# A change to a kernel

A Trainium2 kernel in raw Bass. Each change is traced through the code before it is run; then its result is given, and at the end why.

## The inputs

The reference program's inputs, by name, type and shape:

~~~text
x: float32 [3125, 160]
src: int32 [103125]
dst: int32 [103125]
edge_attr_4: float32 [103125, 4]
edge_attr_64: float32 [103125, 64]
node_vec1: float32 [3125, 1]
L0_gnn_lin1_ws: float32 [64, 64]
L0_gnn_lin1_wv: float32 [32, 32]
L0_gnn_fc_w1: float32 [64, 64]
L0_gnn_fc_w2: float32 [64, 224]
L0_gnn_sc_ws: float32 [64, 96]
L0_gnn_sc_wv: float32 [32, 32]
L0_gnn_lin2_ws: float32 [96, 96]
L0_gnn_lin2_wv: float32 [128, 32]
L1_gnn_W1: float32 [64, 64]
L1_gnn_W2: float32 [32, 64]
L1_gnn_W3: float32 [64, 32]
L1_gnn_W4: float32 [32, 32]
L1_gnn_W5: float32 [32, 32]
L1_gnn_Ws: float32 [64, 64]
L1_gnn_Wv: float32 [32, 32]
~~~

## The kernel

This version passes the check below. Parts that the changes do not touch are left out, as marked.

~~~python
import numpy as np
from contextlib import ExitStack
import concourse.bass as bass
from concourse import mybir
F32 = mybir.dt.float32
I32 = mybir.dt.int32
ALU = mybir.AluOpType
ACT = mybir.ActivationFunctionType
AXX = mybir.AxisListType.X
RMAX = bass.bass_isa.ReduceOp.max
P = 128
N = 3125
E = 103125
NT = -(-N // P)
NPAD = NT * P
S_CH, V_CH = 64, 32
VC = 3 * V_CH
D = S_CH + VC
W_N = 2 * S_CH + 3 * V_CH
S_OUT = 96
PRE = S_OUT + VC
TILES = 7
CHUNKS = ((0, 4), (4, 7))
GROUP = TILES * P
UNROLL = 4
GROUPS = -(-E // GROUP)
ITERS = GROUPS // UNROLL
assert GROUPS == ITERS * UNROLL
E_PAD = GROUPS * GROUP
REAL = -(-E // P) - (GROUPS - 1) * TILES
# ... lines 31 to 33 left out
PAIR = UNROLL // HALVES
WIN = 32
ACC_W = NPAD + WIN
# ... lines 37 to 41 left out
SUM_N = (D, D)
PLANES = tuple(n // WIN for n in SUM_N)
S_ALL, V_ALL = S_OUT + S_CH, 2 * VC
assert S_OUT == VC
ROWS = (S_OUT, D // 2)
# ... lines 47 to 55 stand in the diff
assert LEAD == PERIOD - 1
ROW_TILES = (1, 2)
PARTS = (48, 48, 32)
SHARES = ((0, 12, 12, 12) + (12,) * 4 + (12, 12, 12, 8), (12,) * 8 + (12, 12, 8, 0))
AT_ONCE = 8
assert all(sum(n) == P for n in (PARTS, *SHARES))
LOAD_CHECK = "a transfer with a computed address is checked against the table's end"
def build(nc, x, node_vec, src_idx, src_rows0, src_rows1, src_by_row, node_id, dst_idx, edge_sh, edge_feat, ident, iota, lin_sc, lin_sc_scale,
          fc1, fc2, big0, big0_scale, l1_pair, l1_pair_scale, l1_out, l1_out_scale, out):
    table = [nc.dram_tensor(f"node_table_{l}", (NPAD, D), F32, kind="Internal").ap() for l in range(2)]
# ... lines 66 to 69 left out
    with ctx:
        def sb(name, shape, dt=F32):
            return ctx.enter_context(nc.sbuf_tensor(name, shape, dt))
        def ps(name, shape):
# ... lines 74 to 82 stand in the diff
        a_col = sb("a_col", [P, NT])
        src = sb("src", [P, GROUPS * TILES], I32)
        dst = sb("dst", [P, GROUPS * TILES], I32)
        rel = sb("rel", [P, GROUPS * TILES])
        sh = sb("sh", [P, GROUPS * TILES, 4])
        feat = sb("feat", [P, HALVES, PAIR * HID])
        first = sb("first", [P, GROUPS])
        least = sb("least", [P, 2, GROUPS])
        both = sb("both", [P, 2, GROUPS])
        span = sb("span", [1, GROUPS])
        place = sb("place", [1, GROUPS])
        place_i = sb("place_i", [1, GROUPS], I32)
        turns_f = sb("turns_f", [1, 1])
        turns_i = sb("turns_i", [1, 3], I32)
        zero = sb("zero", [P, 1])
        pool_sb = sb("pool_sb", [P, 2])
        eps_col = sb("eps_col", [P, 1])
        warm = sb("warm", [P, 1])
        ident_sb = sb("ident_sb", [P, P])
# ... lines 102 to 108 stand in the diff
        wout_k = sb("wout_k", [P, 2, D])
        pair = sb("pair", [P, 2 * PLANES[1], P])
        pair_k = sb("pair_k", [P, 2 * PLANES[1], P])
# ... lines 112 to 114 left out
        big1_sb = sb("big1_sb", [P, PLANES[1], D])
        stats = sb("stats", [P, NT, 6])
        mean_var = sb("mean_var", [P, NT, 2])
        rstd = sb("rstd", [P, NT])
        shift = sb("shift", [P, NT])
        sig = sb("sig", [P, 4, S_OUT])
        val = sb("val", [P, 4, D])
        g = sb("g", [P, UNROLL * TILES + 2, D])
        sel = sb("sel", [P, 2, TILES, 4 * WIN])
        turned_all = sb("turned", [P, UNROLL, PLANES[0], WIN])
        lin_sb = sb("lin_sb", [S_OUT, 2, UNROLL * WIN])
# ... lines 126 to 133 stand in the diff
        hid_ps = ps("hid_ps", [P, HID])
        sums = ps("sums", [P, 2, 512])
        mixed = ps("mixed", [P, 512])
        hot = mixed[:, 0:TILES * WIN].rearrange("p (t n) -> p t n", n=WIN)
        steps = mixed[:, TILES * WIN:(TILES + 1) * WIN]
        wanted = mixed[:, 512 - P:512]
        BANKS = 4
        CHUNK_N = [slice(c, min(c + 512, NPAD)) for c in range(0, NPAD, 512)]
        batches = [range(b, b + BATCH) for b in range(0, NT, BATCH)]
        x_in = [sem(f"x_in{b}") for b in range(len(batches))]
# ... lines 144 to 169 left out
        rows_out = sem("rows_out")
# ... lines 171 to 185 left out
        stats1_step = sem("stats1_step")
        var1_step = sem("var1_step")
        root1_done = sem("root1_done")
# ... lines 189 to 194 stand in the diff
        comp_done = sem("comp_done")
        comp_copied = sem("comp_copied")
        node1_done = sem("node1_done")
# ... lines 198 to 208 stand in the diff
            for t in tiles:
                last = nc.vector.bn_stats(stats[:, t, :], X[:, t, :])
            last.then_inc(stats_done, 1)
            dve.wait_ge(stats_done, n + 1)
            for t in tiles:
                last = nc.vector.bn_aggr(mean_var[:, t, :], stats[:, t, :])
            last.then_inc(var_done, 1)
        def root(act, tiles, n, var_done, root_done):
            at = slice(tiles[0], tiles[-1] + 1)
            act.wait_ge(var_done, n + 1)
            nc.scalar.activation(rstd[:, at], mean_var[:, at, 1], ACT.Sqrt, bias=eps_col[:, 0:1]).then_inc(root_done, 1)
        def invert(dve, tiles, n, root_done, half_done, ready):
            at = slice(tiles[0], tiles[-1] + 1)
            dve.wait_ge(root_done, n + 1)
            nc.vector.reciprocal(rstd[:, at], rstd[:, at]).then_inc(half_done, 1)
            dve.wait_ge(half_done, n + 1)
            nc.vector.scalar_tensor_tensor(out=shift[:, at], in0=mean_var[:, at, 0], scalar=-1.0, in1=rstd[:, at],
                                           op0=ALU.mult, op1=ALU.mult).then_inc(ready, 1)
        def normalise(t, ready):
            nc.scalar.activation(H[:, t, :], X[:, t, :], ACT.Relu, scale=rstd[:, t:t + 1], bias=shift[:, t:t + 1]).then_inc(ready, 1)
# ... lines 229 to 235 left out
        def sync_head(sp):
            sp.dma_start(X[:, 0:BATCH, :], x_v[:, 0:BATCH, :]).then_inc(x_in[0], 16)
            sp.dma_start(dst[:], dst_idx).then_inc(dst_in, 16)
            for b, tiles in enumerate(batches[1:], 1):
                sp.dma_start(X[:, tiles[0]:tiles[-1] + 1, :], x_v[:, tiles[0]:tiles[-1] + 1, :]).then_inc(x_in[b], 16)
# ... lines 241 to 247 left out
            for b, tiles in enumerate(batches):
                at = slice(tiles[0], tiles[-1] + 1)
                sp.wait_ge(rows_ready, tiles[-1] + 1)
                sp.dma_start(table_v[0][:, at, :], H[:, at, :]).then_inc(rows_out, 16)
# ... lines 252 to 259 left out
        def gpsimd_head(pool):
            nc.gpsimd.memset(acc0[:, :, NPAD:ACC_W], 0.0).then_inc(pad_clear, 1)
# ... lines 262 to 294 left out
        def vector_head(dve):
            then = Steps(dve, setup_step)
            by_group = dst[:].rearrange("p (g t) -> p g t", t=TILES)
            def rows(tiles):
                for t in tiles:
                    dve.wait_ge(lin_done, t + 1)
                    nc.vector.tensor_scalar(H[:, t, :], banks[:, t % BANKS, 0:D], a_col[:, t:t + 1], None,
                                            ALU.mult).then_inc(rows_ready, 1)
# ... lines 303 to 310 left out
            nc.vector.tensor_tensor(lin[:], lin[:], lin_k[:], ALU.mult).then_inc(lin_ready, 1)
# ... lines 312 to 338 left out
            nc.vector.tensor_scalar(turns_i[:, 2:3], turns_i[:, 1:2], 1.0, None, ALU.add).then_inc(turns_set, 1)
# ... lines 340 to 345 left out
        def windows(then):
            wide = [P, GROUPS, TILES]
# ... lines 348 to 352 left out
        def vector_self(dve):
            for j, at in enumerate(CHUNK_N):
                dve.wait_ge(sc_done[1], j + 1)
                nc.vector.tensor_copy(acc0[:, 1, at], sums[0:S_OUT, 1, 0:at.stop - at.start]).then_inc(sc_ready[1], 1)
            dve.wait_ge(big0_in, 32)
            nc.vector.tensor_tensor(big0_sb[:], big0_sb[:], big0_k, ALU.mult).then_inc(big0_ready, 1)
# ... lines 359 to 361 left out
        def scalar_self(act):
            for j, at in enumerate(CHUNK_N):
                act.wait_ge(sc_done[0], j + 1)
                nc.scalar.activation(acc0[:, 0, at], sums[0:S_OUT, 0, 0:at.stop - at.start], ACT.Copy).then_inc(sc_ready[0], 1)
            act.wait_ge(sc_done[1], len(CHUNK_N))
            nc.scalar.activation(acc[1][:, 0, :], zero[0:ROWS[1], :].to_broadcast([ROWS[1], ACC_W]), ACT.Copy).then_inc(acc1_clear, 1)
# ... lines 368 to 376 left out
        def tensor_head(pe):
            pe.wait_ge(lin_ready, 1)
            for t in range(NT + 1):
                if t < NT:
# ... lines 381 to 384 left out
                    nc.tensor.transpose(sums[:, t % 2, P:2 * P], H[:, t, D - P:D], ident_sb[:]).then_inc(hT_turned, 1)
                if t >= 1:
# ... lines 387 to 390 left out
                    for c, (of, cols) in enumerate(((slice(S_OUT, S_ALL), slice(0, S_CH)),
                                                    (slice(S_ALL, S_ALL + VC), slice(S_CH, D)))):
                        last = nc.tensor.matmul(banks[:, u % BANKS, cols], hT[:, c, u * P:(u + 1) * P], lin[:, of],
                                                start=True, stop=True)
                    last.then_inc(lin_done, 1)
            pe.wait_ge(turns_set, 1)
            pe.wait_ge(rows_ready, NT)
# ... lines 398 to 400 left out
        def edge_layer(layer):
            L = f"l{layer}_"
            own_weights = layer == 0
# ... lines 404 to 407 left out
            gathered = [sem(L + f"gathered{u}") for u in range(UNROLL)]
# ... lines 409 to 421 left out
            named_read = sem(L + "named_read")
            row_landed = [sem(L + f"row_landed{i}") for i in range(2)]
# ... lines 424 to 437 stand in the diff
            def passes(eng):
                total = eng.value_load(turns_i[0:1, 2:3], min_val=1, max_val=-(-N // WIN))
                return eng.Fori(0, total)
            def pass_over(eng, r):
                end = eng.snap(GROUPS * r + GROUPS)
                eng.wait_ge(acc_done, end)
                eng.sem_inc(pass_left, 1)
            def stages(eng, r, stage, last):
                q = eng.snap(ITERS * r)
                e = eng.snap(PERIODS * r + 0) - 1
                for it in range(LEAD):
                    f = eng.snap(q + it)
                    for o in range(UNROLL):
                        stage(f, it, o, UNROLL * it + o, it - LEAD, e, -1)
                with eng.Fori(0, PERIODS - 1) as k:
                    e = eng.snap(PERIODS * r + k)
                    for p in range(PERIOD):
                        it = eng.snap(PERIOD * k + (LEAD + p))
                        f = eng.snap(q + it)
# ... lines 457 to 469 left out
            def by_row_at(p, u, j):
                return j == TILES - 1 and u == UNROLL - 1 and 0 <= p < ROW_TILES[layer]
            def load_by_row(eng, i, k):
                eng.dma_start(by_row[i][:], src_by_row[bass.ds((PERIODS + 1) * i + k, 1), :]).then_inc(by_row_in[layer][i], 16)
            def fetch_rows(eng, which, i, a, b):
                to = slot(i, UNROLL - 1, TILES - 1)
                for c in range(a, b, AT_ONCE):
# ... lines 477 to 479 left out
                    for k, node in zip(range(c, d), nodes):
                        eng.dma_start(g[k:k + 1, to, :], table[layer][bass.ds(node, 1), :]).then_inc(row_landed[i], 16)
            def begin_rows(eng, i, f, e, again):
                if again:
                    eng.wait_ge(prod_done if own_weights else agg_done, eng.snap((2 if own_weights else 1) * UNROLL * f))
                eng.wait_ge(by_row_in[layer][i], eng.snap(16 * e + 16))
                eng.sem_inc(pass_left, 1)
            def sync(sp):
                if not own_weights:
                    load_named(sp, layer, 0)
# ... lines 490 to 496 stand in the diff
                        sync_turn(sp, sp.snap(q + part), part, part, e, 0)
                    with sp.Fori(1, PERIODS) as k:
                        e = sp.snap(PERIODS * r + k)
                        for part in range(PERIOD):
                            it = sp.snap(PERIOD * k + part)
# ... lines 502 to 508 stand in the diff
                    end = sp.snap(16 * f + 32)
                    if own_weights:
                        for h in range(HALVES):
                            sp.wait_ge(feat_in[h], end)
                    sp.wait_ge(named_in[layer], end)
                    rows_end(sp, 0, r)
            def rows_end(eng, i, r):
                eng.wait_ge(by_row_in[layer][i], eng.snap(16 * PERIODS * r + 16 * (PERIODS + 1)))
                eng.sem_inc(pass_left, 1)
            def sync_turn(sp, f, it, part, e, k):
                a, b = sum(PARTS[:part]), sum(PARTS[:part + 1])
                some = a + (b - a) // 4
# ... lines 521 to 527 stand in the diff
                if part == PERIOD - 1:
                    load_by_row(sp, 0, k + 1)
            def more_feat(sp, f, it, h):
                if own_weights:
                    used = sp.snap(UNROLL * f + (h + 1) * PAIR)
                    sp.wait_ge(hid_done, used)
                    if isinstance(it, int):
# ... lines 535 to 542 stand in the diff
                def gather(f, it, u):
                    if it:
                        used = pool.snap((2 if own_weights else 1) * (UNROLL * f + (u + 1 - UNROLL)))
# ... lines 546 to 561 stand in the diff
                        for u in range(UNROLL):
                            gather(f, it, u)
                    if own_weights:
                        nc.gpsimd.tensor_tensor(pool_sb[:, 1:2], pool_sb[:, 0:1], pool_sb[:, 0:1], ALU.add)
                    pass_over(pool, r)
            def scalar(act):
                def silu(f, o, s):
                    act.wait_ge(hid_done, UNROLL * f + (o + 1))
                    if s is None or s >= 2:
                        act.wait_ge(w_done, 2 * UNROLL * f + (2 * o - 2))
                    nc.scalar.activation(hid[:, o % 2, :], hid_ps[:], ACT.Silu,
                                         scale=float(S_CH) ** -0.5).then_inc(silu_done, 1)
# ... lines 574 to 582 stand in the diff
                            act.wait_ge(prod_done, 2 * UNROLL * f + 2 * free)
                        else:
                            act.wait_ge(agg_done, UNROLL * f + free)
                    nc.scalar.activation(g[:, slot(-1, u, TILES - 1), :], found_at[:, i, 0:D], ACT.Copy).then_inc(found_copied, 1)
                def row_part(f, it, o, s, p, e, k):
                    if ROW_TILES[layer] < 2 or o >= UNROLL or p < -1 or (p == PERIOD - 1 and s is not None):
                        return
                    part = (p + 1) % PERIOD
                    tile = e if part else e + 1
                    n = part * UNROLL + o
                    shares = SHARES[layer]
                    a, b = sum(shares[:n]), sum(shares[:n + 1])
# ... lines 595 to 598 left out
                        load_by_row(act, 1, k + 1)
                def stage(f, it, o, s, p, e, k):
                    if own_weights:
# ... lines 602 to 614 stand in the diff
                        if s is None or s + 1 < GROUPS:
                            silu(f, o + 1, None if s is None else s + 1)
                    if o % UNROLL == own_weights and (s is None or s >= UNROLL):
                        copy(f, 1 if o >= UNROLL else 0)
                    row_part(f, it, o, s, p, e, k)
                if ROW_TILES[layer] == 2:
                    load_by_row(act, 1, 0)
                with passes(act) as r:
                    stages(act, r, stage, GROUPS + 2)
                    if ROW_TILES[layer] == 2:
                        rows_end(act, 1, r)
            def vector(dve):
                def select(f, it, o, s):
                    if s is None or s >= 2:
# ... lines 629 to 631 left out
                    n = tiles_of(s)
                    at = bass.ds(UNROLL * TILES * it + TILES * o, n)
                    nc.vector.tensor_tensor(hot[:, 0:n, :], steps.unsqueeze(1).to_broadcast([P, n, WIN]),
                                            rel[:, at].unsqueeze(2).to_broadcast([P, n, WIN]),
                                            ALU.is_equal).then_inc(hot_done, 1)
                    dve.wait_ge(hot_done, UNROLL * f + (o + 1))
                    nc.vector.tensor_tensor(sel[:, o % 2, 0:n, :].rearrange("p t (k n) -> p t k n", k=4),
# ... lines 639 to 665 stand in the diff
                    b = min(b, tiles_of(s))
                    n = b - a
                    w = w_ps[:, h, 0:n, :]
# ... lines 669 to 674 left out
                    def scalars(at, h):
                        return nc.vector.tensor_tensor(blocks(at), w[:, :, h * S_CH:(h + 1) * S_CH].rearrange("p t (m c) -> p t m c", m=2),
                                                       rows[:, :, 0:S_CH].rearrange("p t (m c) -> p t m c", m=2), ALU.mult)
                    def vectors(at, j, i):
                        m = len(at)
                        nc.vector.tensor_tensor(
                            blocks(at),
                            w[:, :, 2 * S_CH + j * V_CH:2 * S_CH + (j + 1) * V_CH].unsqueeze(2).to_broadcast([P, n, m, V_CH]),
# ... lines 683 to 690 left out
                    scalars(AT_W2, 1).then_inc(prod_done, 1 if tiles_of(s) == TILES else 2)
# ... lines 692 to 697 left out
                def accumulate(f, it, some, end):
                    at = it if end else it - 1
                    bases = [dve.value_load(place_i[0:1, bass.ds(UNROLL * at + o, 1)], min_val=0, max_val=NPAD) for o in some]
                    for o, base in zip(some, bases):
# ... lines 702 to 705 left out
                        to = acc[layer][:, :, bass.ds(base, WIN)]
                        nc.vector.tensor_tensor(to, to, lin_out[:, :, o * WIN:(o + 1) * WIN], ALU.add).then_inc(acc_done, 1)
# ... lines 708 to 724 stand in the diff
                    if s is None or 1 <= s <= GROUPS:
                        turn(f, o - 1, None if s is None else s - 1)
# ... lines 727 to 729 left out
                    elif o >= 2 and (s is None or s >= UNROLL):
                        accumulate(f, it, range(2 * (o - 2), 2 * (o - 2) + 2), 0)
                with passes(dve) as r:
                    stages(dve, r, stage, GROUPS + 2)
# ... lines 734 to 737 left out
            def tensor(pe):
# ... lines 739 to 746 left out
                def edge_weights(f, o, h, s):
                    if h == 0:
                        pe.wait_ge(silu_done, UNROLL * f + (o + 1))
                    if s is None or s >= 1:
                        pe.wait_ge(prod_done, 2 * UNROLL * f + (2 * o + h - 1))
                    a, b = CHUNKS[h]
                    for j in range(2):
                        for part, k in ((TOP, 0), (LOW, 1)):
                            if 2 * h + j < len(part) and part[2 * h + j] < tiles_of(s):
                                at = slice(k * S_CH, (k + 1) * S_CH)
                                last = nc.tensor.matmul(w_ps[:, h, part[2 * h + j] - a, 0:W_N],
                                                        hid[at, o % 2, (2 * h + j) * P:(2 * h + j + 1) * P], fc2_sb[at, :],
                                                        tile_position=(k * S_CH, 0), start=True, stop=True)
                    last.then_inc(w_done, 1 if tiles_of(s) == TILES else 2)
                def aggregate(f, o, s, p, e):
                    n = tiles_of(s)
# ... lines 763 to 780 stand in the diff
                        if own_weights:
                            for k in range(4):
                                c, step = PLANE_AT[k]
                                at = slice(k * WIN, (k + 1) * WIN)
                                row = prod[:, o % 2, j, c * WIN:c * WIN + step * width]
                                row = row.rearrange("p (m s n) -> p m s n", s=step, n=WIN)[:, :, 0, :]
                                last = nc.tensor.matmul(sums[at, o % 2, 0:width].rearrange("p (m n) -> p m n", n=WIN),
                                                        sel[:, o % 2, j, at], row,
                                                        tile_position=(0, k * WIN), **first_last)
                        else:
# ... lines 791 to 802 stand in the diff
                    pe.wait_ge(turn_done, UNROLL * f + UNROLL * end)
                    for r in range(2):
                        of = PLANES_OF[layer][r]
                        for m in of:
                            last = nc.tensor.matmul(lin_ps[:, r, :].rearrange("p (u n) -> p u n", n=WIN),
                                                    big[:, m, r * rows_of:(r + 1) * rows_of], turned_all[:, :, m, :],
                                                    start=(m == of[0]), stop=(m == of[-1]))
                    last.then_inc(lin2_done, 1)
                def stage(f, it, o, s, p, e, k):
# ... lines 812 to 822 stand in the diff
                        if s is None or s < GROUPS:
                            edge_weights(f, o, 0, s)
                            if tiles_of(s) == TILES:
                                edge_weights(f, o, 1, s)
                        if s is None or s + 1 < GROUPS:
                            hidden(f, o + 1, None if s is None else s + 1)
                        if s == UNROLL - 1:
                            pe.wait_ge(big0_ready, 1)
                        if s is None or 1 <= s <= GROUPS:
                            aggregate(f, o - 1, before, p, e)
                    else:
                        if s is None or s < GROUPS:
                            aggregate(f, o, s, p, e)
                    if o % UNROLL == own_weights and (s is None or s >= UNROLL):
                        lin2(f, 1 if o >= UNROLL else 0)
                with passes(pe) as r:
                    stages(pe, r, stage, GROUPS + 2)
# ... lines 840 to 843 left out
        def tensor_mid(pe):
            for t in range(NT):
                if t >= BANKS:
                    pe.wait_ge(val_ready, t - BANKS + 1)
                for r in range(2):
                    last = nc.tensor.transpose(banks[:, t % BANKS, r * S_OUT:(r + 1) * S_OUT], acc0[:, r, t * P:(t + 1) * P],
                                               ident_sb[0:S_OUT, 0:S_OUT])
                last.then_inc(node0_done, 1)
            pe.wait_ge(val_ready, NT)
            pe.wait_ge(weights_ready, 1)
            for m in range(PLANES[1]):
                if m >= BANKS:
                    pe.wait_ge(comp_copied, m - BANKS + 1)
                for c in range(2):
                    last = nc.tensor.matmul(banks[:, m % BANKS, 0:D], pair[:, 2 * m + c, :], wout[:, c, :],
                                            start=(c == 0), stop=(c == 1))
                last.then_inc(comp_done, 1)
            pe.wait_ge(comp_copied, PLANES[1])
        def scalar_mid(act):
            def gate(t):
                act.wait_ge(node0_done, t + 1)
                if t >= BANKS:
# ... lines 866 to 890 stand in the diff
        def vector_mid(dve):
            n = 0
            for t in range(NT + 2):
                if t < NT:
# ... lines 895 to 899 left out
                    nc.vector.scalar_tensor_tensor(out=val[:, t % BANKS, 0:S_CH], in0=pre[:, 0:S_CH],
                                                   scalar=a_col[:, t:t + 1], in1=sig[:, t % BANKS, 0:S_CH],
                                                   op0=ALU.mult, op1=ALU.mult)
                    nc.vector.scalar_tensor_tensor(
                        out=val[:, t % BANKS, S_CH:D].rearrange("p (c i) -> p c i", i=3),
                        in0=pre[:, S_OUT:PRE].rearrange("p (c i) -> p c i", i=3), scalar=a_col[:, t:t + 1],
                        in1=sig[:, t % BANKS, S_CH:S_OUT].unsqueeze(2).to_broadcast([P, V_CH, 3]),
                        op0=ALU.mult, op1=ALU.mult).then_inc(val_ready, 1)
                u = t - 2
                if u >= 0:
                    dve.wait_ge(x_ready, u + 1)
                    last = nc.vector.bn_stats(stats[:, u, :], X[:, u, :])
                    if u == parts[n][-1]:
                        last.then_inc(stats1_step, 1)
                        dve.wait_ge(stats1_step, n + 1)
                        for v in parts[n]:
# ... lines 916 to 941 stand in the diff
                if b >= BANKS:
                    pe.wait_ge(y_ready, b - BANKS + 1)
                for t in tiles:
                    for r in range(2):
                        c = (t - tiles[0]) * D + r * ROWS[1]
                        last = nc.tensor.transpose(banks[:, b % BANKS, c:c + ROWS[1]], acc[1][:, r, t * P:(t + 1) * P],
                                                   ident_sb[0:ROWS[1], 0:ROWS[1]])
                last.then_inc(node1_done, 1)
        def vector_tail(dve):
            dve.wait_ge(added, 1)
            for b, tiles in enumerate(thirds):
                at = slice(tiles[0], tiles[-1] + 1)
                dve.wait_ge(node1_done, b + 1)
                got = banks[:, b % BANKS, 0:len(tiles) * D].rearrange("p (t c) -> p t c", c=D)
                nc.vector.scalar_tensor_tensor(out=X[:, at, :], in0=got, scalar=0.0, in1=X[:, at, :],
                                               op0=ALU.max, op1=ALU.add).then_inc(y_ready, 1)
        def store(eng, half):
            for b, tiles in enumerate(thirds):
                if b % 2 == half:
                    at = slice(tiles[0], tiles[-1] + 1)
                    eng.wait_ge(y_ready, b + 1)
                    eng.dma_start(out_v[:, at, :], X[:, at, :]).then_inc(y_out, 16)
        first_layer, second_layer = edge_layer(0), edge_layer(1)
        with nc.Block() as block:
# ... lines 966 to 974 left out
            def _(pool):
                gpsimd_head(pool)
                pool.wait_ge(src_in, 16)
                pool.sem_inc(src_seen, 1)
# ... lines 979 to 1005 left out
def _layer0_planes(ws, wv, sign):
    full = np.zeros((4, BLOCKS, WIN, PRE), np.float32)
    def put(k, at, half, to, weights):
        full[k, at[half], :, to] = weights
# ... lines 1010 to 1012 left out
    for i in range(3):
        a, b, own = (i + 1) % 3, (i + 2) % 3, slice(S_OUT + i, PRE, 3)
# ... lines 1015 to 1048 left out
    to = np.zeros((P, S_ALL + V_ALL), np.float32)
# ... lines 1050 to 1067 left out
def kernel(x, src, dst, edge_attr_4, edge_attr_64, node_vec1, L0_gnn_lin1_ws, L0_gnn_lin1_wv, L0_gnn_fc_w1,
# ... lines 1069 to 1073 left out
    def pad(v, n, mode="constant"):
# ... lines 1075 to 1078 left out
    by_tile = pad(edge_attr_64, E_PAD).reshape(GROUPS, TILES, P, S_CH).transpose(0, 3, 1, 2)
    feat = np.zeros((GROUPS, 2, S_CH, len(TOP), P), np.float32)
    feat[:, 0] = by_tile[:, :, TOP]
    feat[:, 1, :, 0:len(LOW)] = by_tile[:, :, LOW]
    feat = feat.reshape(GROUPS // PAIR, PAIR, P, HID).transpose(0, 2, 1, 3).reshape(GROUPS // PAIR, P, PAIR * HID)
# ... lines 1084 to 1087 left out
    fc1 = np.zeros((P, P), np.float32)
    fc2 = np.zeros((P, W_N), np.float32)
# ... lines 1090 to 1093 left out
    k_v = 64.0 ** -0.5 * 16.0 ** -0.5 * 128.0 ** -0.5
    ks = np.concatenate([_ones(k_s, 64, 96), _ones(k_s * 3.0 ** -0.5, 32, 96)])
    kv = np.concatenate([_ones(k_v, 96, 32), _ones(k_v * 2.0 ** -0.5, 32, 32)])
# ... lines 1097 to 1103 stand in the diff
        "x": pad(x, NPAD),
        "node_vec": np.ascontiguousarray(pad(node_vec1, NPAD).reshape(NT, P).T),
        "src_idx": by_edge(e_src),
        "src_rows0": picked_rows(0),
        "src_rows1": picked_rows(1),
        "src_by_row": np.ascontiguousarray(by_row),
        "node_id": np.arange(NPAD, dtype=np.float32).reshape(NT, P).T.copy(),
        "dst_idx": by_edge(e_dst),
        "edge_sh": by_edge(e_sh),
        "edge_feat": np.ascontiguousarray(feat),
        "ident": np.eye(P, dtype=np.float32),
        "iota": np.tile(np.arange(WIN, dtype=np.float32), (P, 1)),
# ... lines 1116 to 1134 left out
~~~

## The check

Each version is built for the chip and then run in the instruction-level simulator with its race detector on. The run must end, and the outputs must be finite and agree with the reference within bounds. A version can fail by a data race, a semaphore race, a deadlock, NaN or inf, wrong values, a read of memory that it has not written, or a refusal by the build. The simulator fills memory that was never written with NaN and refuses most reads of bytes that still belong to an earlier tile. The race detector takes semaphore waits and drains, with what follows from them, as order. Queue order serves between TensorE's matmuls and transposes, except in the row-tile case below; on another engine it does not order a compute instruction's write after an earlier compute instruction's read, whatever the distance. It also counts as data races, when nothing orders them, two engines on one PSUM bank and 32-partition quadrant, reads included; two matmuls from different row tiles of one tiling mode into one bank and quadrant; and two Pool instructions in which different Q7 cores both read or both write the same 16 partitions, the cores being counted from each operand's start partition. A wait on an engine's compute instruction covers its earlier compute instructions. Most reads of SBUF or PSUM bytes last written under another tensor's name are refused, padding included.

## Change 1, to the kernel above

~~~diff
--- before.py
+++ after.py
@@ -47,9 +47,13 @@
 PLANES_OF = (((1, 3, 4), tuple(range(PLANES[0]))), (tuple(range(PLANES[1])),) * 2)
 BATCH = 5
 ROOT_AT = (4, 10, 14)
-ROOTS = (0, 11, 21, NT)
+ROOTS = (0, 18, NT)
+BY_ACT = 11
+PIECES = (0, 6, BY_ACT, 18, NT)
 THIRD = 3
 PICKED = ((2,), (0, 2))
+MORE_AT = ((), (0,))
+PICK_ROWS = ((2,), (0, 1, 2))
 PERIOD = 3
 LEAD = ITERS % PERIOD
 PERIODS = ITERS // PERIOD
@@ -74,9 +78,10 @@
             return ctx.enter_context(nc.psum_tensor(name, shape, F32))
         def sem(name):
             return ctx.enter_context(nc.semaphore(name))
-        acc0 = sb("acc0", [ROWS[0], 2, ACC_W])
+        acc0_all = sb("acc0", [P, 2, ACC_W])
+        acc0 = acc0_all[0:ROWS[0], :, :]
         acc1 = sb("acc1", [P, 2, ACC_W])
-        acc = (acc0[:], acc1[0:ROWS[1], :, :])
+        acc = (acc0, acc1[0:ROWS[1], :, :])
         hT = acc1[:, :, 0:NPAD]
         X = sb("X", [P, NT, D])
         H = sb("H", [P, NT, D])
@@ -102,7 +107,7 @@
         iota_sb = sb("iota_sb", [P, WIN])
         node_id_sb = sb("node_id_sb", [P, NT])
         by_row = [sb(f"by_row{i}", [1, P], I32) for i in range(2)]
-        named = sb("named", [P, max(map(len, PICKED)), P], I32)
+        named = sb("named", [P, max(map(len, PICK_ROWS)), P], I32)
         lin = sb("lin", [P, S_ALL + V_ALL])
         lin_k = sb("lin_k", [P, S_ALL + V_ALL])
         wout = sb("wout", [P, 2, D])
@@ -126,8 +131,9 @@
         work = sb("work", [P, 2 * HID + 2 * TILES * MSG])
         hid = work[:, 0:2 * HID].rearrange("p (b c) -> p b c", b=2)
         prod = work[:, 2 * HID:].rearrange("p (b t c) -> p b t c", b=2, t=TILES)
-        match = (acc1[:, 1:2, 0:NPAD].rearrange("p b (t e) -> p b t e", e=P),
-                 work[:, 0:2 * NPAD].rearrange("p (b t e) -> p b t e", b=2, e=P))
+        by_tile = lambda row: row.rearrange("p (t e) -> p t e", e=P)
+        match = ((by_tile(acc1[:, 1, 0:NPAD]),),
+                 (by_tile(work[:, 0:NPAD]), by_tile(work[:, NPAD:2 * NPAD]), by_tile(acc0_all[:, 0, 0:NPAD])))
         big0_k = prod[:, 0, :, :].rearrange("p t c -> p (t c)")[:, 0:PLANES[0] * PRE].rearrange("p (m c) -> p m c", c=PRE)
         w_ps = ps("w_ps", [P, 2, 4, 256])
         banks = w_ps[:].rearrange("p h t c -> p (h t c)").rearrange("p (b c) -> p b c", c=512)
@@ -189,6 +195,8 @@
         norm1_step = sem("norm1_step")
         norm1_ready = sem("norm1_ready")
         h1_ready = sem("h1_ready")
+        h1_by_dve = sem("h1_by_dve")
+        scaled = sem("scaled")
         rows1_out = sem("rows1_out")
         added = sem("added")
         weights_ready = sem("weights_ready")
@@ -198,11 +206,12 @@
         y_ready = sem("y_ready")
         y_out = sem("y_out")
         parts = [range(a, b) for a, b in zip(ROOTS, ROOTS[1:])]
+        pieces = [range(a, b) for a, b in zip(PIECES, PIECES[1:])]
         thirds = [range(t, min(t + THIRD, NT)) for t in range(0, NT, THIRD)]
         def load_feat(sp, chunk, h):
             sp.dma_start(feat[:, h, :], edge_feat[bass.ds(chunk, 1), :, :].rearrange("a p c -> (a p) c")).then_inc(feat_in[h], 16)
         def load_named(sp, layer, it):
-            n = len(PICKED[layer])
+            n = len(PICK_ROWS[layer])
             sp.dma_start(named[:, 0:n, :].rearrange("p u e -> p (u e)"),
                          (src_rows0, src_rows1)[layer][bass.ds(it, 1), :].to_broadcast([P, n * P])).then_inc(named_in[layer], 16)
         def spread(dve, tiles, n, stats_done, var_done):
@@ -424,14 +433,24 @@
             match_done = sem(L + "match_done")
             found = sem(L + "found")
             found_copied = sem(L + "found_copied")
-            picked = PICKED[layer]
-            picks = len(picked)
-            by_pool = [TILES - (u in picked) for u in range(UNROLL)]
-            def pick_after(o, s, ahead):
-                u = (o + ahead) % UNROLL
-                if not own_weights and u in picked and (s is None or s + ahead < GROUPS):
-                    return picked.index(u), (o + ahead) // UNROLL
+            more_at, pick_rows = MORE_AT[layer], PICK_ROWS[layer]
+            def picks_of(p):
+                return pick_rows if p in more_at else PICKED[layer]
+            def picks_before(f, p, e):
+                n = len(more_at)
+                return len(PICKED[layer]) * f + (n * e + (n if p < 0 else sum(m < p for m in more_at)) if n else 0)
+            def pick_number(f, p, e, i, nxt=0):
+                if nxt:
+                    f, p, e = f + 1, (p + 1 if p != PERIOD - 1 else 0), (e + 1 if p in (-1, PERIOD - 1) else e)
+                return picks_before(f, p, e) + i
+            def pick_after(o, s, p, ahead):
+                u, nxt = (o + ahead) % UNROLL, (o + ahead) // UNROLL
+                then = picks_of((p + 1) % PERIOD if nxt and p >= -1 else p)
+                if not own_weights and u in then and (s is None or s + ahead < GROUPS):
+                    return then.index(u), nxt
                 return None
+            def fetched(p, s, u):
+                return u in picks_of(p) and not (own_weights and s is not None and s >= GROUPS - UNROLL)
             found_at = sums[:, 0:1, 256:512] if own_weights else banks
             def tiles_of(s):
                 return REAL if s == GROUPS - 1 else TILES
@@ -490,7 +509,7 @@
                 load_by_row(sp, 0, 0)
                 with passes(sp) as r:
                     q = sp.snap(ITERS * r)
-                    sp.wait_ge((rows_out, rows1_out)[layer], 16 * (len(batches), len(parts))[layer])
+                    sp.wait_ge((rows_out, rows1_out)[layer], 16 * (len(batches), len(pieces))[layer])
                     sp.sem_inc(pass_left, 1)
                     e = sp.snap(PERIODS * r)
                     for part in range(PERIOD):
@@ -502,7 +521,7 @@
                             sync_turn(sp, sp.snap(q + it), it, part, e, k)
                     for it in range(PERIOD * PERIODS, ITERS):
                         f = sp.snap(q + it)
-                        more_rows(sp, f, it)
+                        more_rows(sp, f, it, it - (ITERS - PERIOD), sp.snap(PERIODS * r + (PERIODS - 1)))
                         for h in range(HALVES):
                             more_feat(sp, f, it, h)
                     pass_over(sp, r)
@@ -521,7 +540,7 @@
                 if part == 0:
                     begin_rows(sp, 0, f, e, not isinstance(k, int))
                 fetch_rows(sp, mybir.EngineType.SP, 0, a, some)
-                more_rows(sp, f, it)
+                more_rows(sp, f, it, (part - LEAD) % PERIOD, e if part == PERIOD - 1 else e - 1)
                 more_feat(sp, f, it, 0)
                 fetch_rows(sp, mybir.EngineType.SP, 0, some, b)
                 more_feat(sp, f, it, 1)
@@ -535,8 +554,8 @@
                         load_feat(sp, (HALVES * it + HALVES + h) % (HALVES * ITERS), h)
                     else:
                         load_feat(sp, sp.snap(HALVES * it + (HALVES + h)), h)
-            def more_rows(sp, f, it):
-                used = sp.snap(picks * f + picks)
+            def more_rows(sp, f, it, p, e):
+                used = sp.snap(pick_number(f, p, e, 0, 1))
                 sp.wait_ge(named_read, used)
                 load_named(sp, layer, (it + 1) % ITERS if isinstance(it, int) else sp.snap(it + 1))
             def gpsimd(pool):
@@ -546,16 +565,16 @@
                         pool.wait_ge(prod_done if own_weights else agg_done, used)
                         pool.sem_inc(gather_begun, 1)
                     p = (it - LEAD) % PERIOD if it >= LEAD else -1
-                    tiles = min(tiles_of(UNROLL * it + u), by_pool[u] - by_row_at(p, u, TILES - 1))
+                    tiles = min(tiles_of(UNROLL * it + u), TILES - fetched(p, UNROLL * it + u, u) - by_row_at(p, u, TILES - 1))
                     for j in range(tiles):
                         at = TILES * (UNROLL * it + u) + j
                         nc.gpsimd.indirect_dma_start(
                             out=g[:, slot(p, u, j), :], out_offset=None, in_=table[layer],
                             in_offset=bass.IndirectOffsetOnAxis(ap=src[:, at:at + 1], axis=0),
-                        ).then_inc(gathered[u], 16 * (1 if j < tiles - 1 else by_pool[u] - tiles + 1))
+                        ).then_inc(gathered[u], 16 * (1 if j < tiles - 1 else TILES - tiles + 1))
                 with passes(pool) as r:
                     q = pool.snap(ITERS * r)
-                    pool.wait_ge((rows_out, rows1_out)[layer], 16 * (len(batches), len(parts))[layer])
+                    pool.wait_ge((rows_out, rows1_out)[layer], 16 * (len(batches), len(pieces))[layer])
                     pool.sem_inc(gather_begun, 1)
                     for it in range(ITERS):
                         f = pool.snap(q + it)
@@ -574,9 +593,8 @@
                 def copy(f, end):
                     act.wait_ge(lin2_done, f + end)
                     nc.scalar.activation(lin_out, lin_ps, ACT.Copy).then_inc(lin2_copied, 1)
-                def put(f, i, nxt, first):
-                    u = picked[i]
-                    act.wait_ge(found, picks * f + (picks * nxt + i + 1))
+                def put(f, p, e, u, i, nxt, first):
+                    act.wait_ge(found, pick_number(f, p, e, i, nxt) + 1)
                     if not first:
                         free = UNROLL * nxt + u + 1 - UNROLL
                         if own_weights:
@@ -602,13 +620,16 @@
                         if s == GROUPS - 1:
                             nc.scalar.activation(acc[1][:, 1, :], zero[0:ROWS[1], :].to_broadcast([ROWS[1], ACC_W]),
                                                  ACT.Copy).then_inc(acc1_clear, 1)
-                        if o == 1 and (s is None or s < GROUPS):
-                            put(f, 0, 0, s == 1)
+                        if o == 1:
+                            if fetched(p, s, 2):
+                                put(f, p, e, 2, 0, 0, s == 1)
+                            else:
+                                act.sem_inc(found_copied, 1)
                     else:
                         if s == 0:
-                            put(f, 0, 0, True)
-                        if pick_after(o, s, 1):
-                            put(f, *pick_after(o, s, 1), s is not None and s + 1 < UNROLL)
+                            put(f, p, e, 0, 0, 0, True)
+                        if pick_after(o, s, p, 1):
+                            put(f, p, e, (o + 1) % UNROLL, *pick_after(o, s, p, 1), s is not None and s + 1 < UNROLL)
                     if own_weights:
                         if s == 0:
                             silu(f, 0, 0)
@@ -639,27 +660,28 @@
                                             hot[:, 0:n, :].unsqueeze(2).to_broadcast([P, n, 4, WIN]),
                                             sh[:, at, :].unsqueeze(3).to_broadcast([P, n, 4, WIN]),
                                             ALU.mult).then_inc(sel_done, 1)
-                def compare(f, i, nxt, fresh):
+                def compare(f, p, e, u, i, nxt, fresh):
+                    m = pick_number(f, p, e, i, nxt)
                     if i == 0:
                         dve.wait_ge(named_in[layer], 16 * f + (16 * nxt + 16))
                     if i or not fresh:
-                        dve.wait_ge(match_done, picks * f + (picks * nxt + i))
-                    nc.vector.tensor_copy(wanted, named[:, i, :]).then_inc(named_read, 1)
-                    dve.wait_ge(named_read, picks * f + (picks * nxt + i + 1))
+                        dve.wait_ge(match_done, m)
+                    nc.vector.tensor_copy(wanted, named[:, pick_rows.index(u), :]).then_inc(named_read, 1)
+                    dve.wait_ge(named_read, m + 1)
                     if not fresh:
-                        dve.wait_ge(found, picks * f + (picks * nxt + i + 1 - picks))
+                        dve.wait_ge(found, m if own_weights else m - 1)
                     wide = [P, NT, P]
-                    nc.vector.tensor_tensor(match[layer][:, i, :, :], wanted.unsqueeze(1).to_broadcast(wide),
+                    nc.vector.tensor_tensor(match[layer][i], wanted.unsqueeze(1).to_broadcast(wide),
                                             node_id_sb[:].unsqueeze(2).to_broadcast(wide),
                                             ALU.is_equal).then_inc(match_done, 1)
                 def products(f, o, h, s, p, e):
                     u = o % UNROLL
                     dve.wait_ge(w_done, 2 * UNROLL * f + (2 * o + h + 1))
                     if h == 0:
-                        ours = 16 * by_pool[u]
+                        ours = 16 * TILES
                         dve.wait_ge(gathered[u], ours * f + ours * (o // UNROLL + 1))
-                    elif u in picked:
-                        dve.wait_ge(found_copied, picks * f + (picked.index(u) + 1))
+                    elif fetched(p, s, u):
+                        dve.wait_ge(found_copied, pick_number(f, p, e, picks_of(p).index(u)) + 1)
                     elif by_row_at(p, u, TILES - 1):
                         dve.wait_ge(row_landed[p], 16 * P * e + 16 * P)
                     a, b = CHUNKS[h]
@@ -708,17 +730,21 @@
                 def stage(f, it, o, s, p, e, k):
                     if s == 0:
                         dve.wait_ge(node_id_in, 16)
-                        compare(f, 0, 0, True)
+                        compare(f, p, e, PICKED[layer][0], 0, 0, True)
                     if s is None or s < GROUPS:
                         select(f, it, o, s)
-                        if pick_after(o, s, 2):
-                            compare(f, *pick_after(o, s, 2), s is not None and s + 2 < UNROLL)
+                        if pick_after(o, s, p, 2):
+                            compare(f, p, e, (o + 2) % UNROLL, *pick_after(o, s, p, 2), s is not None and s + 2 < UNROLL)
                         if own_weights:
                             products(f, o, 0, s, p, e)
                             if tiles_of(s) == TILES:
                                 products(f, o, 1, s, p, e)
                             if o == UNROLL - 1 and s != GROUPS - 1:
-                                compare(f, 0, 1, False)
+                                if s == GROUPS - 1 - UNROLL:
+                                    dve.sem_inc(named_read, 1)
+                                    dve.sem_inc(match_done, 1)
+                                else:
+                                    compare(f, p, e, 2, 0, 1, False)
                     if s == GROUPS:
                         nc.vector.tensor_scalar(rel[:], rel[:], float(WIN), None, ALU.subtract)
                         nc.vector.tensor_scalar(place[:], place[:], float(WIN), float(NPAD), ALU.add, ALU.min)
@@ -763,18 +789,18 @@
                     pe.wait_ge(sel_done, UNROLL * f + (o + 1))
                     if s is None or s >= 2:
                         pe.wait_ge(turn_done, UNROLL * f + (o - 1))
-                    if own_weights and o == 0:
+                    if own_weights and o == 0 and fetched(p, s, 2):
                         pe.wait_ge(found_copied, f + 1)
                     if o % UNROLL == 1 and (s is None or s >= UNROLL):
                         pe.wait_ge(lin2_copied, f)
                     if not own_weights:
-                        ours = 16 * by_pool[o % UNROLL]
+                        ours = 16 * TILES
                         pe.wait_ge(gathered[o % UNROLL], ours * f + ours * (o // UNROLL + 1))
                     for j in range(n):
                         if not own_weights and by_row_at(p, o % UNROLL, j):
                             pe.wait_ge(row_landed[p], 16 * P * e + 16 * P)
-                        if not own_weights and j == by_pool[o % UNROLL]:
-                            pe.wait_ge(found_copied, picks * f + (picked.index(o % UNROLL) + 1))
+                        if not own_weights and j == TILES - 1 and fetched(p, s, o % UNROLL):
+                            pe.wait_ge(found_copied, pick_number(f, p, e, picks_of(p).index(o % UNROLL)) + 1)
                         if own_weights and j in (a for a, b in CHUNKS):
                             pe.wait_ge(prod_done, 2 * UNROLL * f + (2 * o + (1 if j else 0) + 1))
                         first_last = dict(start=(j == 0), stop=(j == n - 1))
@@ -791,12 +817,12 @@
                             last = nc.tensor.matmul(sums[:, o % 2, 0:D], sel[:, o % 2, j, :],
                                                     g[:, slot(p, o % UNROLL, j), :], **first_last)
                     last.then_inc(agg_done, 1)
-                def find(f, i, nxt, first=False):
+                def find(f, p, e, i, nxt, first=False):
                     if own_weights and not first:
                         pe.wait_ge(turn_done, UNROLL * f - 1)
-                    pe.wait_ge(match_done, picks * f + (picks * nxt + i + 1))
+                    pe.wait_ge(match_done, pick_number(f, p, e, i, nxt) + 1)
                     for t in range(NT):
-                        last = nc.tensor.matmul(found_at[:, i, 0:D], match[layer][:, i, t, :], H[:, t, :],
+                        last = nc.tensor.matmul(found_at[:, i, 0:D], match[layer][i][:, t, :], H[:, t, :],
                                                 start=(t == 0), stop=(t == NT - 1))
                     last.then_inc(found, 1)
                 def lin2(f, end):
@@ -812,11 +838,14 @@
                     before = None if s is None else s - 1
                     if not own_weights:
                         if s == 0:
-                            find(f, 0, 0)
-                        if pick_after(o, s, 1):
-                            find(f, *pick_after(o, s, 1))
-                    elif o == 1 and (s is None or s < GROUPS):
-                        find(f, 0, 0, s == 1)
+                            find(f, p, e, 0, 0)
+                        if pick_after(o, s, p, 1):
+                            find(f, p, e, *pick_after(o, s, p, 1))
+                    elif o == 1:
+                        if fetched(p, s, 2):
+                            find(f, p, e, 0, 0, s == 1)
+                        else:
+                            pe.sem_inc(found, 1)
                     if own_weights:
                         if s == 0:
                             hidden(f, 0, 0)
@@ -866,25 +895,14 @@
                     act.wait_ge(val_ready, t - BANKS + 1)
                 nc.scalar.activation(sig[:, t % BANKS, :], banks[:, t % BANKS, 0:S_OUT], ACT.Sigmoid,
                                      scale=a_col[:, t:t + 1]).then_inc(sig_ready, 1)
-            def finish(n):
-                act.wait_ge(norm1_ready, n + 1)
-                for u in parts[n]:
-                    normalise(u, h1_ready)
             nc.scalar.activation(warm[:], zero[:], ACT.Sigmoid)
             for t in range(NT):
                 gate(t)
-                if t == parts[0][-1] + 4:
-                    root(act, parts[0], 0, var1_step, root1_done)
-                    act.wait_ge(norm1_ready, 1)
-                u = t - (parts[0][-1] + 4)
-                if 0 <= u < len(parts[0]):
-                    normalise(u, h1_ready)
-            for u in range(max(0, NT - (parts[0][-1] + 4)), len(parts[0])):
+            root(act, parts[0], 0, var1_step, root1_done)
+            act.wait_ge(norm1_ready, 1)
+            root(act, parts[1], 1, var1_step, root1_done)
+            for u in range(BY_ACT):
                 normalise(u, h1_ready)
-            root(act, parts[1], 1, var1_step, root1_done)
-            finish(1)
-            root(act, parts[2], 2, var1_step, root1_done)
-            finish(2)
             for m in range(PLANES[1]):
                 act.wait_ge(comp_done, m + 1)
                 nc.scalar.activation(big1_sb[:, m, :], banks[:, m % BANKS, 0:D], ACT.Copy).then_inc(comp_copied, 1)
@@ -916,26 +934,36 @@
                             last = nc.vector.bn_aggr(mean_var[:, v, :], stats[:, v, :])
                         last.then_inc(var1_step, 1)
                         n += 1
-                if t == parts[0][-1] + 4:
-                    invert(dve, parts[0], 0, root1_done, norm1_step, norm1_ready)
-            invert(dve, parts[1], 1, root1_done, norm1_step, norm1_ready)
-            invert(dve, parts[2], 2, root1_done, norm1_step, norm1_ready)
+            for n, tiles in enumerate(parts):
+                invert(dve, tiles, n, root1_done, norm1_step, norm1_ready)
+                dve.wait_ge(norm1_ready, n + 1)
+                own = range(max(tiles[0], BY_ACT), tiles[-1] + 1)
+                for u in own:
+                    last = nc.vector.tensor_scalar(H[:, u, :], X[:, u, :], rstd[:, u:u + 1], shift[:, u:u + 1], ALU.mult, ALU.add)
+                last.then_inc(scaled, 1)
+                dve.wait_ge(scaled, n + 1)
+                at = slice(own[0], own[-1] + 1)
+                nc.vector.tensor_scalar(H[:, at, :], H[:, at, :], 0.0, None, ALU.max).then_inc(h1_by_dve, 1)
             dve.wait_ge(acc1_clear, 2)
             then = Steps(dve, edge_set)
             windows(then)
             dve.wait_ge(pair_in, 64)
             nc.vector.tensor_tensor(pair[:], pair[:], pair_k[:], ALU.mult)
             nc.vector.tensor_tensor(wout[:], wout[:], wout_k[:], ALU.mult).then_inc(weights_ready, 1)
-            dve.wait_ge(h1_ready, NT)
+            dve.wait_ge(h1_ready, BY_ACT)
+            dve.wait_ge(h1_by_dve, len(parts))
             nc.vector.tensor_tensor(X[:], X[:], H[:], ALU.add).then_inc(added, 1)
         def gpsimd_mid(pool):
             for t in range(NT):
                 pool.wait_ge(val_ready, t + 1)
                 nc.gpsimd.tensor_tensor(X[:, t, :], X[:, t, :], val[:, t % BANKS, :], ALU.add).then_inc(x_ready, 1)
         def sync_mid(sp):
-            for tiles in parts:
+            for n, tiles in enumerate(pieces):
                 at = slice(tiles[0], tiles[-1] + 1)
-                sp.wait_ge(h1_ready, tiles[-1] + 1)
+                if tiles[0] < BY_ACT:
+                    sp.wait_ge(h1_ready, tiles[-1] + 1)
+                else:
+                    sp.wait_ge(h1_by_dve, n - len(pieces) + len(parts) + 1)
                 sp.dma_start(table_v[1][:, at, :], H[:, at, :]).then_inc(rows1_out, 16)
         def tensor_tail(pe):
             for b, tiles in enumerate(thirds):
@@ -1097,7 +1125,7 @@
     c0, c1 = (S_CH + V_CH) ** -0.5, (3.0 / (S_CH + 2 * V_CH)) ** 0.5
     inv3, inv6 = 3.0 ** -0.5, 6.0 ** -0.5
     by_turn = e_src.reshape(ITERS, UNROLL, TILES, P)[:, :, TILES - 1, :]
-    picked_rows = lambda layer: np.ascontiguousarray(by_turn[:, PICKED[layer], :].reshape(ITERS, -1))
+    picked_rows = lambda layer: np.ascontiguousarray(by_turn[:, PICK_ROWS[layer], :].reshape(ITERS, -1))
     by_turn_last = e_src.reshape(ITERS, UNROLL, TILES, P)[:, UNROLL - 1, TILES - 1, :]
     by_row = np.concatenate([by_turn_last[[LEAD + i + PERIOD * (k % PERIODS) for k in range(PERIODS + 1)]] for i in range(2)])
     arrays = {
~~~

### Trace

1. Hunks in order.
- Constants: `ROOTS` becomes (0, 18, 25), `PIECES` is (0, 6, 11, 18, 25), with `MORE_AT` and `PICK_ROWS` new.
- `acc0_all` has 128 partitions, and `acc0` is a view of 96 of them.
- `named` grows from 2 to 3 rows. `match` becomes a tuple per layer, its third buffer on `acc0_all`.
- Semaphores `h1_by_dve` and `scaled` are new. `load_named` takes n from `PICK_ROWS`.
- `picks_of`, `picks_before`, `pick_number` and `fetched` are new, and `pick_after` now takes `p`.
- SP: `rows1_out` count, `more_rows` arguments. Pool: tile count and a fixed 16 * 7 per group.
- ACT `put`, DVE `compare`/`products`, PE `find`/`aggregate` use new counts; layer 0's last iteration swaps them for `sem_inc`.
- Mid: ACT normalises 11 tiles, DVE the other 14; `sync_mid` stores four pieces. Host: `picked_rows`.

2. Numbers. NT = 25, NPAD = 3200, D = 160, GROUPS = 116, ITERS = 29, LEAD = 2, PERIODS = 9, REAL = 806 - 805 = 1. `acc0` costs the same bytes per partition and `named` grows by 512 B. The full space total cannot be formed, as several allocations are left out.

3. Do the pick counts agree across engines? Layer 1 has 2 picks per iteration plus one where p = 0. For it = 0, p = -2, e = 9r - 1: `2 * f + (e + 1)` = 2f + 9r. For p = 0 it is 2f + e, for p = 1 it is 2f + e + 1. `nxt` from p = -1 gives p = 0, e + 1 = 9r; from p = 2 it gives p = 0, e + 1. SP's it = 0 passes p = (0 - 2) % 3 = 1 and e = 9r - 1, giving 2(f + 1) + 9r, which matches. SP's it = 27 passes p = 1, e = 9r + 8, giving 2(f + 1) + 9r + 9. The counts match.

4. Can layer 1's match buffers be overwritten early? Buffers run 0,1,0,1, then 0,1,2,0,1. The latest earlier use of a buffer is pick m - 2, and `found` >= m - 1 covers it. The third buffer, `acc0_all[:, 0, 0:NPAD]`, is written whole by `is_equal` before PE reads it. Its old contents were last read by `tensor_mid`; `val_ready` comes after `node0_done` and `sig_ready`, so DVE is behind those reads.

5. Is PSUM bank i free when `find` writes it? At p = 0 the banks are 0, 1, 2; at p = 1 u = 2 takes bank 1, last used for u = 1. PE waited `found_copied` in `aggregate` of u = 1 first. Where layer 1's `lin_ps` and turn outputs lie is left out, so bank 2 cannot be fully cleared.

6. Tile 6 of u = 1 alternates between Pool's gather and ACT's `put`. ACT waits `agg_done` of the previous iteration, which followed `gathered`; Pool's next gather waits `agg_done`, which followed `found_copied`. The gather sums: 6 tiles give 5 * 16 + 32 = 112, 7 tiles give 112, 1 tile gives 16 * 7 = 112. All match `ours`.

7. Mid section. ACT: `root` of 0..17, `norm1_ready` 1, `root` of 18..24, then normalise 0..10. DVE: `invert`, wait `norm1_ready`, scale 11..17, wait `scaled`, max in place; then 18..24. Pieces 2 and 3 wait `h1_by_dve` 1 and 2. X is rewritten only after `h1_ready` 11 and `h1_by_dve` 2. No cycle: ACT's second root needs `var1_step` 2, already made in the tile loop. This closes on those waits.

8. Layer 0's end. At s = 111 (it = 27, o = 3) the code runs `dve.sem_inc(named_read, 1)` and `dve.sem_inc(match_done, 1)` in place of `compare`. Are the increments ordered after earlier ones? `compare` for pick 27 (s = 107) waited `named_read` 28. Products of s = 110 waited `found_copied` 28, which follows `found` 28 and `match_done` 28. So both counts stand at 28 before the increments. PE's `sem_inc(found, 1)` follows its `found_copied` wait at f = 27. At it = 28 group 114 is gathered with 7 tiles, and `products` needs only `gathered`.

9. What else did the skipped `compare` do? It held `dve.wait_ge(named_in[layer], 16 * f + (16 * nxt + 16))`. In pass 0 `load_named(sp, layer, 0)` brings `named_in` to 16, and `more_rows` at it = k loads row k + 1, load number k + 2. At it = 27 SP waits `named_read` >= 28 and issues load 29 (row 28) into `named[:, 0:1, :]`. At it = 28 it waits `named_read` >= 29 and issues load 30 (row `(28 + 1) % 29` = 0) into the same bytes.

10. Does anything make load 29 land before load 30 is issued? `named_read` 29 now comes from the bare `sem_inc` at s = 111. DVE's last `named_in` wait was at s = 107: 16 * 26 + 32 = 448 = 16 * 28, which covers load 28 only. Formerly `compare` at s = 111 waited 464 before its copy gave `named_read` 29; that wait went with the block. SP's loop `for it in range(PERIOD * PERIODS, ITERS)` has only `more_rows` and `more_feat` between the two loads. `more_feat` waits on `hid_done`, which is not the completion of load 29. SP's `named_in` wait for `16 * f + 32` = 480 comes after both are issued.

11. Could order follow indirectly through a later feature load on SP? The feature loads issued after load 29 serve it = 28. PE consumes them in `hidden` for group 112, after `edge_weights(111)`, while DVE's increment needs only `w_done` of 111. That path therefore does not precede the increment. Nor does same-queue order help: the Trainium skill's "DMA: Bandwidth & Descriptors" page states that two DMAs on one engine or queue may finish writing out of order, and that the completion semaphore is the only order.

12. A middle trip shows the contrast: at it = 10, `named_read` 11 comes from a copy after `named_in` 176 = 16 * 11, so load 11 has landed before load 12 is issued. Only the last trip of layer 0 loses this.

13. Weighing. Loads 29 and 30 write the same `named` bytes with different rows and no wait between, on every schedule, in the first layer's first pass. Values would likely come right, since row 28 is unused and row 0 lands late, so the race detector is what should report it. Bank 2 in layer 1 is a lesser doubt behind left-out lines. The forecast is a data race on `named`, unless the detector takes same-queue DMA writes as ordered.

Verdict before the run: it fails with a data race (chance of passing: 27 in 100).

### Result

The version failed with a data race.

~~~text
RaceCondition: Single-core race (core 0)
WRITE(named) without proper synchronization with prior op WRITE(named) that updates named_in0 to 464, but this WRITE only waited on named_in0 >= 448. Both are SDMA packets (numbered per (queue, engine) ring, over the whole run, in the order their producers registered them): prior is packets on HWDGE queue of SP (qSPDynamicHW) engines 0,1,2,3,4,5,6,7,8,9,10,11,12,13,14,15 (#1268 on engine 0); current is packets on HWDGE queue of SP (qSPDynamicHW) engines 0,1,2,3,4,5,6,7,8,9,10,11,12,13,14,15 (#1271 on engine 0): same ring (engine 0), but no packet from #1268 up to (not including) #1271 carries  [cut]
Prior Instruction I-2119 :  SP DMACopy wait:S[l0_named_read]>=R[SP_tmp_2116] out=[dt.int32@named_set:[[384, 128], [1, 128]]] in=[dt.int32@src_rows0_dram_set+3584:[[0, 128], [1, 128]]] queue=qSPDynamicHW mode=Copy oob_is_err=True cce_op=AluOpType.bypass single_packet=False ant_dge_precooked=True  update:S[named_in0]+=16
Current Instruction I-2135 :  SP DMACopy wait:S[l0_named_read]>=R[SP_tmp_2132] out=[dt.int32@named_set:[[384, 128], [1, 128]]] in=[dt.int32@src_rows0_dram_set:[[0, 128], [1, 128]]] queue=qSPDynamicHW mode=Copy oob_is_err=True cce_op=AluOpType.bypass single_packet=False ant_dge_precooked=True  update:S[named_in0]+=16
~~~

## Trying a fix

Steps 9 and 10 found this fault. The message's 464 is the count the prior load I-2119 brings; 448 is all that I-2135 had behind it. The bare `dve.sem_inc(named_read, 1)` lost `compare`'s wait, so DVE must again wait for 16 * 27 + 32 = 464 before releasing SP.

~~~diff
--- before.py
+++ after.py
@@ -742,4 +742,5 @@
                             if o == UNROLL - 1 and s != GROUPS - 1:
                                 if s == GROUPS - 1 - UNROLL:
+                                    dve.wait_ge(named_in[layer], 16 * f + 32)
                                     dve.sem_inc(named_read, 1)
                                     dve.sem_inc(match_done, 1)
~~~

SP issues the last load only after `named_read` 29, and DVE now gives that count only after `named_in` 464, so the two writes are ordered in every pass. No count or space changes. No cycle appears: SP issues the awaited load on `named_read` 28, which DVE gave at s = 107. What remains is a fault the first one hid, perhaps in the other bare increments or in layer 1's use of bank 2 behind left-out lines. Chance of passing: 73 in 100.

The patched version passed the check.

The run confirms that `named_in` 464 ahead of the increment orders the two loads; the patched version was not run on a chip. It cures the fault and adds no order beyond what the kernel had before the change: DVE can again be held at s = 111 for row 28, as the dropped `compare` held it, while its copy and match stay skipped. The forecast's doubts about the other bare increments and bank 2 drew no report, in the simulator only.

## Why change 1 failed

The rule is in the message and in the Trainium skill's "DMA: Bandwidth & Descriptors": one queue does not order two DMAs' writes; the completion semaphore does.

Before the change, `compare` at s = 111 held the landing wait ahead of the copy that raised `named_read`, so SP's own wait on that count also covered the landing.

On a chip the two writes are equally unordered. Row 28 is not compared in that pass, so outputs would suffer only if a second pass read row 0 from bytes that row 28 had overwritten late (not run); how many passes the data needs is not printed.

The trace in hindsight. The forecast before the first run was right, and steps 9 and 10 decided it.

Step 9 rests in part on left-out lines: the first load of layer 0 is not printed, since `load_named(sp, layer, 0)` stands under `if not own_weights`; the message's 464 = 16 * 29 bears out the count.

Step 5 left open bank 2, with its neighbours in left-out lines; the patched version keeps those lines and passes, which settles it for the simulator only. Step 13's "Values would likely come right" is a guess, not run. The verdict's doubt whether same-queue DMA writes count as ordered is settled: they do not.

To carry over. When a change replaces a consumer by a bare semaphore increment to keep counts even, list the waits that consumer held: here the increment freed a DMA buffer whose last load nobody had waited for, and queue order does not order two DMA writes.
